# A change to a kernel

A Trainium2 kernel in Tile for eight cores. Each change is traced through the code before it is run; then its result is given, and at the end why.

## The inputs

From the reference program:

~~~python
kernel_name = 'mk_prb_d1_jaxref_r4_b32457'
~~~

The reference program's inputs, by name, type and shape, before any split over the cores:

~~~text
L0_attn_x: bfloat16 [4, 1024, 256]
L0_attn_Wq: bfloat16 [256, 256]
L0_attn_Wk: bfloat16 [256, 64]
L0_attn_Wv: bfloat16 [256, 64]
L0_attn_Wo: bfloat16 [256, 256]
L0_ffn_router_weight: bfloat16 [16, 256]
L0_ffn_router_bias: bfloat16 [16]
L0_ffn_w_gate: bfloat16 [16, 128, 256]
L0_ffn_w_up: bfloat16 [16, 128, 256]
L0_ffn_w_down: bfloat16 [16, 256, 128]
~~~

## The kernel

This version passes the check below.

~~~python
import concourse.bass as bass
import concourse.tile as tile
from concourse import mybir
from concourse.libnrt import (
    PhysicalAddress,
    get_dma_mask_from_physical,
    logical_to_physical_core_id,
)
BF = mybir.dt.bfloat16
F32 = mybir.dt.float32
ACTF = mybir.ActivationFunctionType
ALU = mybir.AluOpType
ENG = mybir.EngineType
AX = mybir.AxisListType
N_RANKS = 8
NJ = 4
NG = 4
NE = 16
def input_shard_spec():
    every = ("core_a", "core_b", "hbm")
    return {
        "L0_attn_x": (("core_a", "core_b"), "hbm", None),
        "L0_ffn_w_gate": (every, None, None),
        "L0_ffn_w_up": (every, None, None),
        "L0_ffn_w_down": (every, None, None),
    }
def _phys(arm, rank):
    first = arm.logical - arm.logical % N_RANKS
    return logical_to_physical_core_id(first + rank, arm.node_id_4 & 1, trn_type="TRN2")
def _send(tcc, arm, to_rank, sem, pairs):
    me, to = arm.pa.phys, _phys(arm, to_rank)
    mask = get_dma_mask_from_physical(me, to)
    pa = PhysicalAddress.from_phys(to)
    engines = [e for e in range(16) if mask >> e & 1]
    per = len(engines) // len(pairs)
    transfers = []
    for k, (src, dst) in enumerate(pairs):
        m = sum(1 << e for e in engines[k * per:(k + 1) * per])
        transfers.append(
            bass.RemoteDMATransfer(
                dma_engine_mask=m,
                srcs=[src],
                dsts=[bass.Dst(dst, rid=pa.rid, pnc=pa.pnc, write_sem=sem.sem)],
                alu_op=bass.HOSTGEN_ALU_COPY,
            )
        )
    tcc.remote_dma_fused(transfers)
def _n_engines(arm, frm, to):
    return bin(get_dma_mask_from_physical(_phys(arm, frm), _phys(arm, to))).count("1")
def kernel(tc, ins, outs):
    nc = tc.nc
    v, act, pe, pool, sp = nc.vector, nc.scalar, nc.tensor, nc.gpsimd, nc.sync
    out = outs[0]
    x_in = ins["L0_attn_x"]
    with (
        tc.manual_schedule(),
        tc.sbuf_pool(name="const", bufs=1) as cp,
        tc.sbuf_pool(name="work", bufs=2) as wp,
        tc.sbuf_pool(name="prob", bufs=26) as prp,
        tc.psum_pool(name="ps_s", bufs=3) as ps_s,
        tc.psum_pool(name="ps_a", bufs=1) as ps_a,
        tc.psum_pool(name="ps_b", bufs=1) as ps_b,
        tc.tile_pool(name="dram", bufs=1, space=bass.MemoryType.DRAM) as dp,
    ):
        x_sb = cp.tile([128, NJ, 256], BF, name="x_sb")
        kvx = cp.tile([128, 2560], BF, name="kvx")
        kvo = cp.tile([128, 2560], BF, name="kvo")
        gath = cp.tile([128, NJ, N_RANKS, 256], BF, name="gath")
        x_v = x_in[0].rearrange("(p j) h -> p j h", j=NJ)
        wk_sb = cp.tile([128, 2, 64], BF, name="wk_sb")
        wv_sb = cp.tile([128, 2, 64], BF, name="wv_sb")
        wq_sb = cp.tile([128, 2, 256], BF, name="wq_sb")
        wg_n = cp.tile([128, 2, 256], BF, name="wg_n")
        wu_n = cp.tile([128, 2, 256], BF, name="wu_n")
        wd_n = cp.tile([128, 2, 2, 128], BF, name="wd_n")
        rw_sb = cp.tile([NE, 256], BF, name="rw_sb")
        bias_b = cp.tile([128, NE], BF, name="bias_b")
        sp.dma_start(out=x_sb[:, 0:2], in_=x_v[:, 0:2])
        act.dma_start(out=x_sb[:, 2:4], in_=x_v[:, 2:4])
        sp.dma_start(out=wk_sb[:], in_=ins["L0_attn_Wk"].rearrange("(c p) n -> p c n", p=128))
        sp.dma_start(out=wq_sb[:], in_=ins["L0_attn_Wq"].rearrange("(c p) n -> p c n", p=128))
        sp.dma_start(out=rw_sb[:], in_=ins["L0_ffn_router_weight"][:, :])
        sp.dma_start(out=wg_n[:], in_=ins["L0_ffn_w_gate"].rearrange("e i h -> i e h"))
        sp.dma_start(out=wu_n[:], in_=ins["L0_ffn_w_up"].rearrange("e i h -> i e h"))
        for e in range(2):
            sp.dma_start(out=wd_n[:, e], in_=ins["L0_ffn_w_down"][e].rearrange("(c p) i -> p c i", p=128))
        sp.dma_start(out=wv_sb[:], in_=ins["L0_attn_Wv"].rearrange("(c p) n -> p c n", p=128))
        sp.dma_start(out=bias_b[:], in_=ins["L0_ffn_router_bias"][:].partition_broadcast(128))
        warm = cp.tile([128, 512], BF, name="warm")
        v.memset(warm[:], 0.0)
        tick = cp.tile([128, 1], F32, name="tick")
        eps = cp.tile([128, 1], F32, name="eps")
        v.memset(eps[:], 1e-5)
        act.activation(tick[:], eps[:], ACTF.Sqrt)
        ident = cp.tile([128, 128], BF, name="ident")
        pool.memset(ident[:], 0.0)
        pool.affine_select(out=ident[:], in_=ident[:], compare_op=ALU.not_equal, fill=1.0,
                           base=0, pattern=[[-1, 128]], channel_multiplier=1)
        wk_p = cp.tile([128, 2, NG, 4, 32], BF, name="wk_p")
        wq_p = cp.tile([128, 2, NG, 4, 32], BF, name="wq_p")
        v.memset(wk_p[:], 0.0)
        v.memset(wq_p[:], 0.0)
        wgu_o = cp.tile([128, 2, 4, 128], BF, name="wgu_o")
        wd_o = cp.tile([128, 2, 2, 128], BF, name="wd_o")
        wgu_a = cp.tile([128, N_RANKS, 2, 4, 128], BF, name="wgu_a")
        wd_a = cp.tile([128, N_RANKS, 2, 2, 128], BF, name="wd_a")
        xT = cp.tile([128, 2, 512], BF, name="xT")
        rwT = cp.tile([128, 2, NE], BF, name="rwT")
        comb = cp.tile([128, NJ, NE], BF, name="comb")
        combT = cp.tile([NE, 512], BF, name="combT")
        cb = cp.tile([128, NE, 512], BF, name="cb")
        scr = dp.tile([NE, 512], BF, name="scr")
        wt = ps_s.tile([128, 2, 8, 128], BF, name="wt", tag="s")
        px = ps_s.tile([128, 2, 2, 512], BF, name="px", tag="s")
        wmp = ps_s.tile([128, 2, 512], F32, name="wmp", tag="s")
        def keep_warm(n):
            for i in range(n):
                pe.matmul(wmp[:, 0, :], lhsT=warm[:, 0:128], rhs=warm[:], start=True, stop=True)
        keep_warm(7)
        for j in range(NJ):
            if j == 2:
                for c in range(2):
                    pe.transpose(px[:, 1, c, 0:NE], rw_sb[:, 128 * c:128 * c + 128], ident[0:NE, 0:NE])
            for c in range(2):
                pe.transpose(px[:, 0, c, 128 * j:128 * j + 128], x_sb[:, j, 128 * c:128 * c + 128], ident[:])
        for e in range(2):
            for c in range(2):
                pe.transpose(wt[:, 0, 4 * e + c, :], wg_n[:, e, 128 * c:128 * c + 128], ident[:])
            for c in range(2):
                pe.transpose(wt[:, 0, 4 * e + 2 + c, :], wu_n[:, e, 128 * c:128 * c + 128], ident[:])
        for e in range(2):
            for c in range(2):
                pe.transpose(wt[:, 1, 2 * e + c, :], wd_n[:, e, c, :], ident[:])
        for g in range(NG):
            pool.tensor_copy(
                wk_p[:, :, g, :, 0:16],
                wk_sb[:, :, 16 * g:16 * g + 16].unsqueeze(2).to_broadcast([128, 2, 4, 16]))
            pool.tensor_copy(
                wq_p[:, :, g, :, 0:16], wq_sb[:, :, 64 * g:64 * g + 64].rearrange("p c (h d) -> p c h d", d=16))
            if g == 0:
                st = cp.tile([128, NJ, 6], F32, name="st")
                mv = cp.tile([128, NJ, 2], F32, name="mv")
                std = cp.tile([128, NJ], F32, name="std")
                rstd = cp.tile([128, NJ], F32, name="rstd")
                xn = cp.tile([128, NJ, 256], BF, name="xn")
                for jj in (0, 2):
                    for j in (jj, jj + 1):
                        v.bn_stats(st[:, j, :], x_sb[:, j, :])
                    for j in (jj, jj + 1):
                        v.bn_aggr(mv[:, j, :], st[:, j, :])
                act.activation(std[:], mv[:, :, 1], ACTF.Sqrt, bias=eps[:, 0:1])
                v.tensor_copy(rwT[:], px[:, 1, :, 0:NE])
                v.reciprocal(rstd[:], std[:])
                act.activation(tick[:], eps[:], ACTF.Exp)
                for j in range(NJ):
                    v.tensor_scalar(
                        xn[:, j, :], x_sb[:, j, :], mv[:, j, 0:1], rstd[:, j:j + 1],
                        op0=ALU.subtract, op1=ALU.mult)
        v_own = kvo[:, 2048:].rearrange("p (j g d) -> p j g d", j=4, g=NG)
        pool.memset(kvo[:, 2048:], 1.0)
        ones = cp.tile([128, 128], BF, name="ones")
        pool.memset(ones[:], 1.0)
        sel = cp.tile([128, 4], BF, name="sel")
        pool.memset(sel[:], 0.0)
        pool.affine_select(out=sel[:], in_=sel[:], compare_op=ALU.not_equal, fill=1.0,
                           base=-16, pattern=[[-32, 4]], channel_multiplier=1)
        tri = cp.tile([128, 4, 4], F32, name="tri")
        pool.memset(tri[:], 1.0)
        pool.affine_select(out=tri[:], in_=tri[:], compare_op=ALU.is_gt, fill=0.0,
                           base=0, pattern=[[1, 4], [-1, 4]], channel_multiplier=0)
        wo_p = cp.tile([128, NG, 256], BF, name="wo_p")
        pool.memset(wo_p[:], 0.0)
        wo_v = ins["L0_attn_Wo"].rearrange("(g h d) n -> h d g n", g=NG, h=4)
        for h in range(4):
            sp.dma_start(out=wo_p[32 * h:32 * h + 16, :, :], in_=wo_v[h])
        xnT = cp.tile([128, 2, 512], BF, name="xnT")
        pts = [ps.tile([128, 512], BF, name="pt", tag="m") for ps in (ps_a, ps_b)]
        for j in range(NJ):
            for c in range(2):
                pe.transpose(pts[c][:, 128 * j:128 * j + 128], xn[:, j, 128 * c:128 * c + 128], ident[:])
        keep_warm(2)
        v.tensor_copy(xnT[:, 0], pts[0][:])
        v.tensor_copy(xnT[:, 1], pts[1][:])
        act.copy(xT[:], px[:, 0])
        v.tensor_copy(wgu_o[:].rearrange("p e b n -> p (e b) n"), wt[:, 0])
        v.tensor_copy(wd_o[:].rearrange("p e b n -> p (e b) n"), wt[:, 1, 0:4])
        qT = cp.tile([128, NG, 512], BF, name="qT")
        pq = {}
        def project(g):
            kp = ps_a.tile([128, 512], F32, name="kp", tag="m")
            qp = ps_b.tile([128, 512], F32, name="qp", tag="m")
            for w_p, o in ((wk_p, kp), (wq_p, qp)):
                for c in range(2):
                    pe.matmul(o[:], lhsT=w_p[:, c, g].rearrange("p h d -> p (h d)"), rhs=xnT[:, c, :],
                              start=c == 0, stop=c == 1)
            pq[g] = (kp, qp)
        def evac_k(g, eng=None):
            if eng is act:
                act.copy(kvo[:, 512 * g:512 * g + 512], pq[g][0][:])
            else:
                v.tensor_copy(kvo[:, 512 * g:512 * g + 512], pq[g][0][:])
        def evac_q(g, lo=0, hi=512):
            v.tensor_copy(qT[:, g, lo:hi], pq[g][1][:, lo:hi])
        def project_v():
            vp = ps_a.tile([128, 4, 64], F32, name="vp", tag="m")
            for j in range(NJ):
                for c in range(2):
                    pe.matmul(vp[:, j, :], lhsT=xnT[:, c, 128 * j:128 * j + 128], rhs=wv_sb[:, c, :],
                              start=c == 0, stop=c == 1)
            v.tensor_copy(v_own[:, :, :, 0:16], vp[:].rearrange("p j (g d) -> p j g d", g=NG))
        with tc.collective(replica_groups=[list(range(N_RANKS))], shared_outs=[kvx[:], gath[:], wgu_a[:], wd_a[:]], sems=3 + NJ) as tcc:
            def send_w(k):
                for dst, src in (((wgu_a, wgu_o), (wd_a, wd_o))[k],):
                    tcc.remote_dma_broadcast_einops(
                        dst[:].rearrange("p r e b n -> p r (e b n)"), src[:].rearrange("p e b n -> p (e b n)"),
                        remote_sem=tcc.sems[1 + NJ + k], repeat="R p f -> S p R f")
            def recv_w(k):
                tcc.wait_inc(tcc.sems[1 + NJ + k], 16, acquire=[(wgu_a, wd_a)[k][:]])
            def send_kv():
                for arm in tc.SwitchCoreId([ENG.Pool], n=256):
                    me = arm.logical % N_RANKS
                    _send(tcc, arm, me ^ 1, tcc.sems[0],
                          [(kvo[:], kvx[:])])
            def recv_kv():
                tcc.wait_inc(tcc.sems[0], 16, acquire=[kvx[:]])
            late = []
            sh = [128, NJ, NE]
            sh4 = [128, NJ, 4, 4]
            def f32t(name, shape):
                return cp.tile(shape, F32, name=name)
            cs, t1, t2, t3 = f32t("cs", [128, NE]), f32t("t1", sh), f32t("t2", sh), f32t("t3", sh)
            th, sc, s = f32t("th", sh), f32t("sc", sh), f32t("s", sh)
            pr, gs, c1, c2 = f32t("pr", [128, 16, 6]), f32t("gs", [128, NJ, 4]), f32t("c1", sh4), f32t("c2", sh4)
            bt, gm, pen = f32t("bt", [128, 16]), f32t("gm", [128, 16]), f32t("pen", [128, 16])
            mk, m8, rp = f32t("mk", [128, 16, 4]), f32t("m8", [128, NJ, 8]), f32t("rp", sh)
            pk, ws, wsum, wr = f32t("pk", sh), f32t("ws", sh), f32t("wsum", [128, NJ]), f32t("wr", [128, NJ])
            lp = wmp[:, 1, 0:(NJ + 1) * NE].rearrange("p (j e) -> p j e", e=NE)
            s4 = s[:].rearrange("p j (g k) -> p (j g) k", k=4)
            other = gs[:].unsqueeze(2).to_broadcast(sh4)
            this = gs[:].unsqueeze(3).to_broadcast(sh4)
            mkj = mk[:].rearrange("p j k -> p (j k)").rearrange("p (j e) -> p j e", e=NE)
            def logits():
                for j in range(NJ):
                    for c in range(2):
                        pe.matmul(lp[:, j, :], lhsT=xT[:, c, 128 * j:128 * j + 128], rhs=rwT[:, c, :],
                                  start=c == 0, stop=c == 1)
                for c in range(2):
                    pe.matmul(lp[:, NJ, :], lhsT=ones[:], rhs=rwT[:, c, :], start=c == 0, stop=c == 1)
            def tt(o, a, b, op):
                return lambda: v.tensor_tensor(o, a, b, op=op)
            def ts(o, a, x, y, op0, op1=None):
                if op1 is None:
                    return lambda: v.tensor_scalar(o, a, x, None, op0=op0)
                return lambda: v.tensor_scalar(o, a, x, y, op0=op0, op1=op1)
            def red(o, a, op):
                return lambda: v.tensor_reduce(o, a, axis=AX.X, op=op)
            chain_a = [
                lambda: v.tensor_copy(cs[:], lp[:, NJ, :]),
                tt(t1[:], cs[:].unsqueeze(1).to_broadcast(sh), mv[:, :, 0:1].to_broadcast(sh), ALU.mult),
                tt(t2[:], lp[:, 0:NJ, :], t1[:], ALU.subtract),
                tt(t3[:], t2[:], rstd[:].unsqueeze(2).to_broadcast(sh), ALU.mult),
            ]
            chain_b = [
                ts(sc[:], th[:], 0.5, 0.5, ALU.mult, ALU.add),
                tt(s[:], sc[:], bias_b[:].unsqueeze(1).to_broadcast(sh), ALU.add),
                tt(pr[:, :, 0:2], s4[:, :, 0:2], s4[:, :, 2:4], ALU.add),
                tt(pr[:, :, 2:4], s4[:, :, 0:4:2], s4[:, :, 1:4:2], ALU.add),
                tt(pr[:, :, 4:5], s4[:, :, 0:1], s4[:, :, 3:4], ALU.add),
                tt(pr[:, :, 5:6], s4[:, :, 1:2], s4[:, :, 2:3], ALU.add),
                red(gs[:].rearrange("p j g -> p (j g)"), pr[:], ALU.max),
                tt(c1[:], other, this, ALU.is_gt),
                tt(c2[:], other, this, ALU.is_equal),
                tt(c2[:], c2[:], tri[:].unsqueeze(1).to_broadcast(sh4), ALU.mult),
                tt(c1[:], c1[:], c2[:], ALU.add),
                red(bt[:], c1[:].rearrange("p j g k -> p (j g) k"), ALU.add),
                ts(gm[:], bt[:], 1.5, None, ALU.is_lt),
                ts(pen[:], gm[:], 1.0, 1e9, ALU.subtract, ALU.mult),
                tt(mk[:], s4, gm[:].unsqueeze(2).to_broadcast([128, 16, 4]), ALU.mult),
                tt(mk[:], mk[:], pen[:].unsqueeze(2).to_broadcast([128, 16, 4]), ALU.add),
            ]
            chain_b += [lambda j=j: v.max(m8[:, j, :], mkj[:, j, :]) for j in range(NJ)]
            chain_b += [lambda: v.tensor_copy(m8[:, :, 4:8], m8[:, :, 0:1].to_broadcast([128, NJ, 4]))]
            chain_b += [lambda j=j: v.match_replace(rp[:, j, :], m8[:, j, :], mkj[:, j, :], -3e38) for j in range(NJ)]
            chain_b += [
                ts(pk[:], rp[:], -1e38, None, ALU.is_lt),
                tt(ws[:], sc[:], pk[:], ALU.mult),
                red(wsum[:], ws[:], ALU.add),
                ts(wsum[:], wsum[:], 1e-20, 0.8, ALU.add, ALU.mult),
                lambda: v.reciprocal(wr[:], wsum[:]),
                tt(comb[:], ws[:], wr[:].unsqueeze(2).to_broadcast(sh), ALU.mult),
            ]
            def step(n):
                for _ in range(min(n, len(chain_b))):
                    chain_b.pop(0)()
            def router_c():
                p3 = ps_b.tile([NE, 512], BF, name="p3", tag="m")
                for j in range(NJ):
                    pe.transpose(p3[:, 128 * j:128 * j + 128], comb[:, j, :], ident[:])
                v.tensor_copy(combT[:], p3[:])
                sp.dma_start(out=scr[:], in_=combT[:])
                for q in range(4):
                    sp.dma_start(out=cb[:, 4 * q:4 * q + 4, :],
                                 in_=scr[4 * q:4 * q + 4, :].partition_broadcast(128))
            hT = cp.tile([128, NE, 512], BF, name="hT")
            plain = []
            def expert(e):
                up = ps_b.tile([128, 512], F32, name="up", tag="m")
                for c in range(2):
                    pe.matmul(up[:], lhsT=wgu_a[:, e // 2, e % 2, 2 + c, :], rhs=xnT[:, c, :], start=c == 0, stop=c == 1)
                gp = ps_a.tile([128, 512], F32, name="gp", tag="m")
                for c in range(2):
                    pe.matmul(gp[:], lhsT=wgu_a[:, e // 2, e % 2, c, :], rhs=xnT[:, c, :], start=c == 0, stop=c == 1)
                uc = wp.tile([128, 512], BF, name="uc", bufs=4)
                if e < 6:
                    v.tensor_copy(uc[:], up[:])
                    plain.append(e)
                else:
                    v.tensor_tensor(uc[:], up[:], cb[:, e, :], op=ALU.mult)
                def rest():
                    thx = wp.tile([128, 512], F32, name="thx")
                    act.activation(thx[:], gp[:], ACTF.Tanh, scale=0.5)
                    a1 = wp.tile([128, 512], BF, name="a1", bufs=4)
                    v.scalar_tensor_tensor(a1[:], thx[:], 1.0, gp[:], op0=ALU.add, op1=ALU.mult)
                    pool.tensor_tensor(hT[:, e, :], a1[:], uc[:], op=ALU.mult)
                late.append(rest)
            def combine(e):
                pool.tensor_tensor(hT[:, e, :], hT[:, e, :], cb[:, e, :], op=ALU.mult)
            on = cp.tile([128, NJ, NG, 128], BF, name="on")
            osb = cp.tile([128, NJ, NG, 128], BF, name="osb")
            probs = {}
            ots = {}
            def av(j, g, sides=(0, 1)):
                if sides[0] == 0:
                    ots[j, g] = ps_b.tile([128, 128], F32, name="ot", tag="m")
                ot = ots[j, g]
                for s in sides:
                    kv = kvo if s == 0 else kvx
                    vv = kv[:, 2048:].rearrange("p (j g d) -> p j g d", j=4, g=NG)
                    for c in range(4):
                        for h in range(4):
                            pe.matmul(ot[32 * h:32 * h + 32, :], lhsT=vv[:, c, g, :],
                                      rhs=probs[j, s, g][h // 2][:, h % 2, c, :],
                                      start=s == 0 and c == 0, stop=s == 1 and c == 3, skip_group_check=True)
                if sides[-1] == 1:
                    v.tensor_copy(osb[:, j, g, :], ot[:])
            rrs = {}
            def post_a(j, gs, ps=ps_b, tag="m"):
                sm = ps.tile([128, 16], F32, name="sm", tag=tag)
                for g in gs:
                    pe.matmul(sm[:, 4 * g:4 * g + 4], lhsT=osb[:, j, g, :], rhs=sel[:], start=True, stop=True)
                rr = wp.tile([128, 16], BF, name="rr")
                with nc.allow_low_precision("the normalizer is rounded as the probabilities are"):
                    v.reciprocal(rr[:, 4 * gs[0]:4 * gs[-1] + 4], sm[:, 4 * gs[0]:4 * gs[-1] + 4])
                rrs[j] = rr
            def post_b(j, gs, ps=ps_b, tag="m"):
                rr = rrs[j]
                rb = ps.tile([128, NG, 128], F32, name="rb", tag=tag)
                for g in gs:
                    for h in range(4):
                        pe.matmul(rb[32 * h:32 * h + 32, g, :],
                                  lhsT=rr[:, 4 * g + h:4 * g + h + 1].to_broadcast([128, 32]),
                                  rhs=ident[:], start=True, stop=True)
                sl = slice(gs[0], gs[-1] + 1)
                v.tensor_tensor(on[:, j, sl], osb[:, j, sl], rb[:, sl], op=ALU.mult)
            ys = {}
            def y_ffn(j, lo, hi):
                if lo == 0:
                    ys[j] = ps_a.tile([128, 256], F32, name="y", tag="m")
                for e in range(lo, hi):
                    pe.matmul(ys[j][:], lhsT=hT[:, e, 128 * j:128 * j + 128],
                              rhs=wd_a[:, e // 2, e % 2].rearrange("p c i -> p (c i)"), start=e == 0, stop=False)
            def y_attn(j, gs):
                for g in gs:
                    pe.matmul(ys[j][:], lhsT=on[:, j, g, :], rhs=wo_p[:, g, :], start=False, stop=g == NG - 1)
                if gs[-1] == NG - 1:
                    ob = wp.tile([128, 256], BF, name="ob")
                    v.tensor_tensor(ob[:], ys[j][:], x_sb[:, j, :], op=ALU.add)
                    ys[j] = ob
            def emit(j):
                ob = ys[j]
                for arm in tc.SwitchCoreId([ENG.Pool, ENG.SP], n=256):
                    me = arm.logical % N_RANKS
                    if me:
                        _send(tcc, arm, 0, tcc.sems[1 + j], [(ob[:], gath[:, j, me, :])])
                    else:
                        total = sum(_n_engines(arm, r, 0) for r in range(1, N_RANKS))
                        tcc.wait_inc(tcc.sems[1 + j], total, acquire=[gath[:, j]])
                        o_v = out.rearrange("b (s p j) h -> p (b s) j h", s=2, j=NJ)
                        sp.dma_start(out=o_v[:, 0, j, :], in_=ob[:])
                        sp.dma_start(out=o_v[:, 1:N_RANKS, j, :], in_=gath[:, j, 1:N_RANKS, :])
            pairs = [(0, 0, g) for g in range(NG)] + [(1, 0, g) for g in range(NG)]
            pairs += [(0, 1, g) for g in range(NG)] + [(1, 1, g) for g in range(NG)]
            pairs += [(j, s, g) for j in (2, 3) for g in range(NG) for s in range(2)]
            def scores(i):
                j, s, g = pairs[i]
                kv = kvo if s == 0 else kvx
                t = [ps_s.tile([128, 2, 4, 128], F32, name="sc_t", tag="s") for _ in range(2)]
                for c in range(4):
                    for h in range(4):
                        pe.matmul(t[h // 2][:, h % 2, c, :],
                                  lhsT=kv[32 * h:32 * h + 32, 512 * g + 128 * c:512 * g + 128 * c + 128],
                                  rhs=qT[32 * h:32 * h + 32, g, 128 * j:128 * j + 128],
                                  start=True, stop=True)
                return t
            avs = {}
            for g in range(NG):
                avs[9 + g] = (0, g)
                avs[13 + g] = (1, g)
                avs[18 + 2 * g] = (2, g)
                if g < 3:
                    avs[26 + 2 * g] = (3, g)
            ALL = (0, 1, 2, 3)
            units = []
            for j in range(NJ):
                first = 25 if j == 2 else 20
                if j < 3:
                    units.append((first, 0.2, post_a, (j, ALL)))
                for q in range(4):
                    units.append((20, 0.53, y_ffn, (j, 4 * q, 4 * q + 4)))
                    if q == 1 and j < 3:
                        units.append((20, 0.4, post_b, (j, ALL)))
                if j < 3:
                    units.append((20, 0.53, y_attn, (j, ALL)))
                    units.append((20, 0.0, emit, (j,)))
            logits()
            project(0)
            evac_k(0, act)
            for f in chain_a[:3]:
                f()
            evac_q(0, 0, 128)
            cur = scores(0)
            chain_a[3]()
            evac_q(0, 128, 512)
            project(1)
            evac_k(1)
            evac_q(1, 0, 128)
            send_w(0)
            credit = 0.0
            units_j = [0, 1, 2]
            for i in range(32):
                if i < 31:
                    if i == 6:
                        recv_kv()
                    if i in avs:
                        av(*avs[i])
                    nxt = scores(i + 1)
                probs[pairs[i]] = []
                for k in range(2):
                    p = prp.tile([128, 2, 4, 128], BF, name="pr_t")
                    act.activation(p[:].rearrange("p a b c -> p (a b c)"),
                                   cur[k][:].rearrange("p a b c -> p (a b c)"), ACTF.Exp, scale=0.25)
                    probs[pairs[i]].append(p)
                    if i == 0 and k == 0:
                        act.activation(th[:], t3[:], ACTF.Tanh, scale=0.5)
                cur = nxt
                for f in late:
                    f()
                late.clear()
                if i == 0:
                    evac_q(1, 128, 512)
                    project(2)
                    step(2)
                    evac_k(2)
                    step(2)
                    evac_q(2)
                    step(2)
                    project(3)
                    evac_k(3)
                    step(2)
                    evac_q(3)
                    step(3)
                elif i == 1:
                    project_v()
                    send_kv()
                    step(2)
                    step(99)
                    send_w(1)
                elif i == 3:
                    router_c()
                    recv_w(0)
                if 4 <= i < 20:
                    expert(i - 4)
                if i >= 9 and plain:
                    combine(plain.pop(0))
                if i == 19:
                    recv_w(1)
                if i >= 20:
                    credit = min(credit, 0.5) + 1.45 - (0.63 if i in avs else 0.0)
                    if units and units[0][2] is emit:
                        units.pop(0)[2](units_j.pop(0))
                    while units and credit > 0 and units[0][0] <= i:
                        _, cost, f, a = units.pop(0)
                        f(*a)
                        credit -= cost
                        if f is y_attn:
                            break
            for _, _, f, a in units:
                f(*a)
            post_a(3, (0, 1, 2), ps_s, "s")
            post_b(3, (0, 1, 2), ps_s, "s")
            y_attn(3, (0, 1, 2))
            av(3, 3)
            post_a(3, (3,))
            post_b(3, (3,))
            y_attn(3, (3,))
            emit(3)
~~~

## The check

Each version is built for the chip and then run in the instruction-level simulator with its race detector on. The run must end, and the outputs must be finite and agree with the reference within bounds. A version can fail by a data race, a semaphore race, a deadlock, NaN or inf, wrong values, a read of memory that it has not written, or a refusal by the build. The simulator fills memory that was never written with NaN and refuses most reads of bytes that still belong to an earlier tile. Tile gives a tile its slot at its first write; tiles of one tag take their slots in the order in which the code first writes them, while other ready work may be reordered; a deadlock over slots is found when the kernel is built.

## Change 1, to the kernel above

~~~diff
--- before.py
+++ after.py
@@ -156,6 +156,15 @@
                     v.tensor_scalar(
                         xn[:, j, :], x_sb[:, j, :], mv[:, j, 0:1], rstd[:, j:j + 1],
                         op0=ALU.subtract, op1=ALU.mult)
+        selq = cp.tile([128, NG, 16], BF, name="selq")
+        pool.memset(selq[:], 0.0)
+        for h in range(4):
+            pool.memset(selq[32 * h:32 * h + 32].rearrange("p g m -> p (g m)")[:, h:64:20], 1.0)
+        k2m = cp.tile([16, 1], F32, name="k2m")
+        k2x = cp.tile([16, 1], F32, name="k2x")
+        q2m = cp.tile([16, 1], F32, name="q2m")
+        big = cp.tile([32, 32], F32, name="big")
+        pool.memset(big[:], 0.0)
         v_own = kvo[:, 2048:].rearrange("p (j g d) -> p j g d", j=4, g=NG)
         pool.memset(kvo[:, 2048:], 1.0)
         ones = cp.tile([128, 128], BF, name="ones")
@@ -208,7 +217,7 @@
                     pe.matmul(vp[:, j, :], lhsT=xnT[:, c, 128 * j:128 * j + 128], rhs=wv_sb[:, c, :],
                               start=c == 0, stop=c == 1)
             v.tensor_copy(v_own[:, :, :, 0:16], vp[:].rearrange("p j (g d) -> p j g d", g=NG))
-        with tc.collective(replica_groups=[list(range(N_RANKS))], shared_outs=[kvx[:], gath[:], wgu_a[:], wd_a[:]], sems=3 + NJ) as tcc:
+        with tc.collective(replica_groups=[list(range(N_RANKS))], shared_outs=[kvx[:], gath[:], wgu_a[:], wd_a[:], k2x[:]], sems=4 + NJ) as tcc:
             def send_w(k):
                 for dst, src in (((wgu_a, wgu_o), (wd_a, wd_o))[k],):
                     tcc.remote_dma_broadcast_einops(
@@ -221,6 +230,70 @@
                     me = arm.logical % N_RANKS
                     _send(tcc, arm, me ^ 1, tcc.sems[0],
                           [(kvo[:], kvx[:])])
+            sq = cp.tile([128, NG, 512], BF, name="sq")
+            def squares(src, g):
+                pool.tensor_tensor(sq[:, g], src, src, op=ALU.mult)
+            def norms(o, ps):
+                n2 = ps.tile([16, 512], F32, name="n2", tag="m")
+                for g in range(NG):
+                    pe.matmul(n2[:], lhsT=selq[:, g], rhs=sq[:, g], start=g == 0, stop=g == NG - 1)
+                v.tensor_reduce(o[:], n2[:], axis=AX.X, op=ALU.max)
+            def send_k2():
+                for arm in tc.SwitchCoreId([ENG.Pool], n=256):
+                    me = arm.logical % N_RANKS
+                    _send(tcc, arm, me ^ 1, tcc.sems[3 + NJ], [(k2m[:], k2x[:])])
+            def recv_k2():
+                tcc.wait_inc(tcc.sems[3 + NJ], 16, acquire=[k2x[:]])
+            def flag():
+                km = cp.tile([16, 1], F32, name="km")
+                v.tensor_tensor(km[:], k2m[:], k2x[:], op=ALU.max)
+                v.tensor_tensor(big[0:16, 0:1], q2m[:], km[:], op=ALU.mult)
+                bigT = cp.tile([32, 32], F32, name="bigT")
+                v.transpose(bigT[:], big[:])
+                bm = cp.tile([1, 1], F32, name="bm")
+                v.tensor_reduce(bm[:], bigT[0:1, :], axis=AX.X, op=ALU.max)
+                fl = cp.tile([1, 1], mybir.dt.int32, name="fl")
+                v.tensor_scalar(fl[:], bm[:], 16.0 * 3600.0, None, op0=ALU.is_gt)
+                return nc.values_load(fl[0:1, 0:1], engines=[ENG.PE, ENG.Activation, ENG.DVE],
+                                      min_val=0, max_val=1)
+            def with_row_max(done, ahead, ahead_t):
+                onec = cp.tile([128, 1], F32, name="onec")
+                v.tensor_reduce(onec[:], sel[:], axis=AX.X, op=ALU.add)
+                mxs = cp.tile([128, 2, NJ * NG * 4], F32, name="mxs")
+                for j in range(NJ):
+                    for g in range(NG):
+                        for h in range(4):
+                            for s_, (kv, ps) in enumerate(((kvo, ps_a), (kvx, ps_b))):
+                                t = ps.tile([128, 512], F32, name="qk", tag="m")
+                                pe.matmul(t[:], lhsT=qT[32 * h:32 * h + 32, g, 128 * j:128 * j + 128],
+                                          rhs=kv[32 * h:32 * h + 32, 512 * g:512 * g + 512], start=True, stop=True)
+                                n = (j * NG + g) * 4 + h
+                                v.tensor_reduce(mxs[:, s_, n:n + 1], t[:], axis=AX.X, op=ALU.max)
+                mneg = cp.tile([128, NJ * NG, 128], BF, name="mneg")
+                v.memset(mneg[:], 0.0)
+                v.tensor_tensor(mxs[:, 0], mxs[:, 0], mxs[:, 1], op=ALU.max)
+                v.tensor_scalar(mneg[:, :, 16:128:32], mxs[:, 0].rearrange("p (a h) -> p a h", h=4), -1.0, None,
+                                op0=ALU.mult)
+                for j in range(NJ):
+                    for g in range(NG):
+                        t = ps_a.tile([128, 128], BF, name="mt", tag="m")
+                        pe.transpose(t[:], mneg[:, j * NG + g, :], ident[:])
+                        qs = qT[:, g, 128 * j:128 * j + 128]
+                        v.tensor_tensor(qs, qs, t[:], op=ALU.add)
+                for kv in (kvo, kvx):
+                    v.tensor_scalar(kv[:, 0:2048], kv[:, 0:2048], onec[:, 0:1], None, op0=ALU.add)
+                for i in range(done):
+                    j, s_, g = pairs[i]
+                    kv = kvo if s_ == 0 else kvx
+                    for h in range(4):
+                        t = (ps_a, ps_b)[h % 2].tile([128, 4, 128], F32, name="sr", tag="m")
+                        for c in range(4):
+                            pe.matmul(t[:, c, :],
+                                      lhsT=kv[32 * h:32 * h + 32, 512 * g + 128 * c:512 * g + 128 * c + 128],
+                                      rhs=qT[32 * h:32 * h + 32, g, 128 * j:128 * j + 128], start=True, stop=True)
+                        act.activation(probs[pairs[i]][h // 2][:, h % 2].rearrange("p c q -> p (c q)"),
+                                       t[:].rearrange("p c q -> p (c q)"), ACTF.Exp, scale=0.25)
+                scores(ahead, ahead_t)
             def recv_kv():
                 tcc.wait_inc(tcc.sems[0], 16, acquire=[kvx[:]])
             late = []
@@ -391,10 +464,11 @@
             pairs = [(0, 0, g) for g in range(NG)] + [(1, 0, g) for g in range(NG)]
             pairs += [(0, 1, g) for g in range(NG)] + [(1, 1, g) for g in range(NG)]
             pairs += [(j, s, g) for j in (2, 3) for g in range(NG) for s in range(2)]
-            def scores(i):
+            def scores(i, t=None):
                 j, s, g = pairs[i]
                 kv = kvo if s == 0 else kvx
-                t = [ps_s.tile([128, 2, 4, 128], F32, name="sc_t", tag="s") for _ in range(2)]
+                if t is None:
+                    t = [ps_s.tile([128, 2, 4, 128], F32, name="sc_t", tag="s") for _ in range(2)]
                 for c in range(4):
                     for h in range(4):
                         pe.matmul(t[h // 2][:, h % 2, c, :],
@@ -475,13 +549,26 @@
                     step(2)
                     step(99)
                     send_w(1)
+                    for g in range(NG):
+                        squares(kvo[:, 512 * g:512 * g + 512], g)
                 elif i == 3:
+                    norms(k2m, ps_a)
+                    send_k2()
+                    for g in range(NG):
+                        squares(qT[:, g, :], g)
                     router_c()
                     recv_w(0)
+                elif i == 6:
+                    recv_k2()
+                    norms(q2m, ps_a)
+                    unsafe = flag()
                 if 4 <= i < 20:
                     expert(i - 4)
                 if i >= 9 and plain:
                     combine(plain.pop(0))
+                if i == 8:
+                    with tc.If(unsafe > 0):
+                        with_row_max(9, 9, nxt)
                 if i == 19:
                     recv_w(1)
                 if i >= 20:
~~~

### Trace

1. Hunks in diff order.
- Hunk 1 adds `selq`, `k2m`, `k2x`, `q2m` and `big` in `cp`, with Pool memsets.
- Hunk 2 lists `k2x` in `shared_outs` and raises `sems` from 3+NJ = 7 to 4+NJ = 8.
- Hunk 3 adds `sq` and the functions `squares`, `norms` (one PSUM tile, tag "m"), `send_k2`, `recv_k2`, `flag`, and `with_row_max` (PSUM tiles `qk`, `mt`, `sr`, tag "m" of `ps_a` and `ps_b`).
- Hunk 4 lets `scores` write into given tiles.
- Hunk 5 places the calls at i = 1, 3, 6 and 8, the last inside `tc.If(unsafe > 0)`.

2. `selq` contents. The flat view has 64 columns, and `[:, h:64:20]` hits h, h+20, h+40, h+60. Column h+20g equals 16g + (4g+h), so group g has its one in column 4g+h. For h = 0 these are 0, 20, 40, 60; for h = 3 they are 3, 23, 43, 63, all in range. The memset to 0.0 precedes the ones on the same tile, and each start partition is a multiple of 32. The product with `sq` gives a squared norm per head, since rows 16 to 31 of each head are zero through `v.memset(wk_p[:], 0.0)` and `v.memset(wq_p[:], 0.0)`. Contents are right.

3. Semaphore indices. Existing uses are 0 (kv), 1 to 4 (`1 + j`), and 5 and 6 (`1 + NJ + k`). The new one is `3 + NJ` = 7, the last of eight. No other increment targets index 7, so only the partner's `k2m` transfer can meet that wait. Does 16 match the count? `_send` with one pair uses every engine of the mask between me and me^1, the same mask as `send_kv`, whose wait is also 16. With 16 partitions, each of 16 engines has a row to carry. The wait acquires `k2x[:]` before `flag` reads it.

4. Are `sq`, `k2m` and `q2m` written before they are read? At i = 1, after `project_v` and `send_kv`, Pool squares the four `kvo` groups; `evac_k(0)` to `evac_k(3)` were all emitted by the end of i = 0. At i = 3, `norms(k2m, ps_a)` reads all of `sq`; then `squares(qT[:, g, :], g)` overwrites it, a WAR that Tile tracks. At i = 6, `norms(q2m, ps_a)` reads the new squares. `flag` then reads `k2m`, `k2x` and `q2m`, all written. `big` is zeroed in full by Pool, then column 0 of rows 0 to 15 is written, so the 32×32 transpose reads defined bytes. The VectorE page of the Trainium skill gives its transpose as 32×32 blocks into SBUF, which is the shape here.

5. Operand legality. `n2` is [16, 512] F32, 2 KiB, one bank. Pool touches only SBUF (`kvo`, `qT`, `sq`). `v.tensor_tensor(qs, qs, t[:], op=ALU.add)` has one PSUM input, which the PSUM page allows. `mt` is a BF16 transpose of BF16 data with 128 contiguous columns. `onec` is a reduction into F32. SBUF growth is about 9 KiB per partition, chiefly `sq` 4 KiB and `mneg` 4 KiB. The large tiles of the earlier version (26 × 2 KiB of `prob`, `gath`, `wgu_a`, `cb`, `hT` at 16 KiB each, `wd_a` 8 KiB and the rest) come to roughly 187 KiB, so about 196 KiB against some 208 KiB.

6. Arithmetic of the guarded body. `sel` has ones at partitions 16, 48, 80 and 112, so `onec` is 1 there and 0 elsewhere. Adding it to the K part sets row 16 of each head to 1, and `mneg[:, :, 16:128:32]` places the negated maximum in the matching row of `qT`. The score becomes qk minus the row maximum. At i = 8, `probs` holds pairs 0 to 8, matching `done` = 9, and `nxt` is `scores(9)`, matching `ahead` = 9. No `av` has run, since `avs` starts at 9. The logic holds together.

7. Engines of the guarded body. The value is loaded on PE, Activation and DVE. The body uses `pe`, `act` and `v` only; no Pool or SP instruction appears inside. That set agrees.

8. PSUM slots of tag "m". `ps_a` and `ps_b` have `bufs=1`, hence one slot each. At i = 3, the preceding `ps_a` tile is `vp`, evacuated in `project_v`, so `n2` gets the slot and is reduced at once. At i = 6, does `gp` of an earlier expert block `n2`? In the loop, `for f in late: f()` comes before the `elif i == 6` branch, so the `rest` of expert(1), emitted at i = 5, has been traced. Its readers, the Tanh and the `scalar_tensor_tensor`, precede `n2`. That one closes.

9. i = 8 has another order. Trace it: `scores(9)`; the two Exp activations of pair 8; `late` runs the `rest` of expert(3) and is cleared; then `expert(8 - 4)` = expert(4). It writes `up` in `ps_b`, writes `gp` in `ps_a`, evacuates `up` with `v.tensor_copy(uc[:], up[:])`, and ends with `late.append(rest)`. The `rest` of expert(4) is not traced here; it waits for the `late` loop of i = 9. Only then come the readers of `gp`: `act.activation(thx[:], gp[:], ...)` and `v.scalar_tensor_tensor(a1[:], thx[:], 1.0, gp[:], ...)`.

10. Directly after expert(4), still at i = 8, `with_row_max(9, 9, nxt)` is entered. Its first PSUM tile is for j = 0, g = 0, h = 0, s_ = 0: `t = ps.tile([128, 512], F32, name="qk", tag="m")` with `ps` = `ps_a`. Its first write is a `pe.matmul` that needs the only `ps_a` slot. The slot belongs to `gp` of expert(4) until both readers finish.

11. Can those readers run first? The Tanh sits on Activation and the `scalar_tensor_tensor` on DVE, both traced after the `If`. Both engines take part in the `If`: DVE reduces each `qk`, and Activation does the `sr` exponentials. The DVE instruction that frees `gp` stands behind DVE's own `v.tensor_reduce(mxs[:, s_, n:n + 1], t[:], ...)`, which needs the `qk` matmul, which needs the slot. The cycle is PE, DVE, PE.

12. Could reordering lift `rest` above the conditional? The whole kernel is under `tc.manual_schedule()`, and an `If` is one unit whose instructions do not interleave with those outside. Moving `rest` ahead of the whole unit would be the one escape; the printed code asks for no such move. Elsewhere the slot order is kept by hand: `late` always runs before the next `gp`. Whether the branch is taken does not matter, since slots are assigned at build.

13. Remaining place: the WAR of the guarded add on `kvo` against the outgoing `send_kv` is a source read of a traced transfer, so Tile has the dependency. `scores(ahead, ahead_t)` rewrites tiles not yet read by their Exp at i = 9, which is harmless.

14. Weighing. Indices, counts, contents and legality hold. The fault is the single `ps_a` slot at i = 8: `qk` is requested while `gp` of expert(4) still has its readers ahead in `late`. It is met at the build, before any value exists, on every input. The forecast is a slot deadlock reported by the build; the residual doubt is a scheduler hoisting `rest` over the `If`.

Verdict before the run: it deadlocks (chance of passing: 10 in 100).

### Result

The version deadlocked.

~~~text
concourse.bass_interp.DeadlockException: Deadlock detected!
Tile qk_1241 (needed by I-1237, BassTileConditionalBlock from kernel.py::570) is waiting for a slot of tag 'm' of pool 'ps_a' (bufs=1); all of that tag's slots are held by gp_1232.
If the tiles on a line above must be live at the same time, raise bufs= for their tag or give some of them another tag.
Core 0, ins I-1912, InstMatmult from kernel.py::414 deadlocked waiting for instruction I-1684, InstActivation from kernel.py::294 to complete in instruction I-1912
Core 0, ins I-1912, InstMatmult from kernel.py::414 deadlocked waiting for instruction I-1237, BassTileConditionalBlock from kernel.py::570 to start in instruction I-1912
Core 0, ins I-1912, InstMatmult from kernel.py::414 deadlocked waiting for instruction I-1890, InstMatmult from kernel.py::291 to start in instruction I-1912
Core 0, ins I-1913, InstMatmult from kernel.py::414 deadlocked waiting for instruction I-1690, InstActivation from kernel.py::294 to complete in instruction I-1913
Core 0, ins I-1913, InstMatmult from kernel.py::414 deadlocked waiting for instruction I-1890, InstMatmult from kernel.py::291 to start in instruction I-1913
Core 0, ins I-1913, InstMatmult from kernel.py::414 deadlocked waiting for instruction I-1912, InstMatmult from kernel.py::414 to start in instruction I-1913
Core 0, ins I-1914, InstMatmult from kernel.py::414 deadlocked waiting for instruction I-1913, InstMatmult from kernel.py::414 to start in instruction I-1914
Core 0, ins I-1914, InstMatmult from kernel.py::414 deadlocked waiting for instruction I-1912, In
~~~

## Trying a fix

Steps 9 to 11 found it: `qk_1241`, first needed by conditional block I-1237, waits for the one `ps_a` slot, held by `gp_1232` of expert(4). Its readers are still in `late`. The repair tried here traces them before the `If`; the DeadlockException's text is cut.

~~~diff
--- before.py
+++ after.py
@@ -568,4 +568,7 @@
                     combine(plain.pop(0))
                 if i == 8:
+                    for f in late:
+                        f()
+                    late.clear()
                     with tc.If(unsafe > 0):
                         with_row_max(9, 9, nxt)
~~~

The Tanh and `scalar_tensor_tensor` of expert(4) now precede the `If`, so `gp` frees its slot; `up` is already evacuated. Both `n2` tiles follow finished readers, and clearing `late` prevents a second run at i = 9. No tile or count is added. Doubt remains over faults the build stop hid: the flag load, the small `k2m` transfer, space, and the rewrites of `kvo` and `kvx` inside the branch. A pass is more likely than not. Chance of passing: 69 in 100.

The patched version passed the check.

The patched version passed, which confirms that the postponed readers of `gp` were the fault; it was not run on a chip. The patch cures it: both readers are now traced before the block, and the change keeps all its parts. The pass does not show that the guarded branch was ever taken. By the same rule, a block placed directly after `late.clear()`, before `expert(i - 4)`, would find the slot free too.

## Why change 1 failed

The message and the builder's rule decide the case: a tag with `bufs=1` gives its slot to a new tile only after every reader of the old one, and a conditional block is ordered as one unit. Before the change, the `late` loop of each trip traced the readers of one `gp` ahead of the next tile of `ps_a`, so the single slot was enough.

On a chip. The build stops while the instructions are being ordered, so no program exists and nothing reaches a chip.

The trace in hindsight. Steps 9 to 11 decided it, and the patched version bears them out. The failed build settles the doubt of steps 12 and 14: the builder did not lift `rest` over the conditional block. Step 3's row per engine for the `k2m` transfer and step 13's tracking of the `kvo` rewrite against the outgoing send rested partly on unprinted builder behaviour. The patched version keeps both, and no second fault was named. Whether the guarded body's arithmetic is right on data that sets `unsafe` is not shown by the printed result.

To carry over. When a conditional block that takes tiles of a tag is added to a loop with postponed readers, check which tiles hold that tag's slots at the block's place and whether all their readers are already traced. If every slot is held by a tile that still has a reader behind the block, on an engine that the block uses, and that reader is not moved ahead of the block, as here under `tc.manual_schedule()`, the block can never get its slot.
